# Tail rework of the recommender kernel: part of the last attended sums moved to ScalarE and GpSimd, and the interest bias folded into the first batch-norm shift

A Trainium2 kernel in raw Bass, reviewed for correctness before it was run.

## The reference

~~~python
import numpy as np
import jax
import jax.numpy as jnp
def _softmax(x, axis=-1):
    return jax.nn.softmax(x, axis=axis)
def _gelu(x):
    return jax.nn.gelu(x, approximate=True)
def _silu(x):
    return jax.nn.silu(x)
def _sigmoid(x):
    return jax.nn.sigmoid(x)
def _layernorm(x, axis=-1, eps=1e-05):
    m = jnp.mean(x, axis=axis, keepdims=True)
    v = jnp.var(x, axis=axis, keepdims=True)
    return (x - m) / jnp.sqrt(v + eps)
def _scatter_add(tgt, idx, src, axis=0):
    return tgt.at[idx].add(src)
def _segment_sum(src, seg, n):
    return jax.ops.segment_sum(src, seg, n)
kernel_name = 'mk_rec_standalone_d1_rec_r8_1fd4c3'
def setup_inputs(seed: int=0):
    np.random.seed(seed)
    _w = jnp.asarray
    def _rec_inputs():
        import jax
        import jax.numpy as jnp
        _rk = jax.random.key(seed)
        r_candidate_features = -0.000928989 + 1.00043 * jax.random.normal(jax.random.fold_in(_rk, 1), (512, 128), jnp.float32)
        r_history_features = -7.74141e-05 + 0.99993 * jax.random.normal(jax.random.fold_in(_rk, 2), (512, 200, 128), jnp.float32)
        r_history_length = jax.random.randint(jax.random.fold_in(_rk, 3), (512,), 1, 201, jnp.int32)
        return (r_candidate_features, r_history_features, r_history_length)
    r_candidate_features, r_history_features, r_history_length = _rec_inputs()
    def _L0_rec_setup():
        import jax, jax.numpy as jnp
        import numpy as np
        B, S, F, E, A = (1024, 200, 128, 64, 64)
        H1, H2, H3 = (128, 64, 32)
        EPS = 1e-05
        def _bn(x, g, be, m, v):
            return (x - m) * jax.lax.rsqrt(v + EPS) * g + be
        key = jax.random.key(seed)
        ks = jax.random.split(key, 24)
        w = lambda k, shape: jax.random.normal(k, shape, dtype=jnp.float32) * 0.05
        inp = {'candidate_features': jax.random.normal(ks[0], (B, F), dtype=jnp.float32), 'history_features': jax.random.normal(ks[1], (B, S, F), dtype=jnp.float32), 'history_length': jax.random.randint(ks[2], (B,), 1, S + 1, dtype=jnp.int32), 'Wi': w(ks[3], (F, E)), 'bi': jnp.zeros((E,), jnp.float32), 'Wq': w(ks[4], (E, A)), 'Wk': w(ks[5], (E, A)), 'Wv': w(ks[6], (A,)), 'W1': w(ks[7], (3 * E, H1)), 'b1': jnp.zeros((H1,), jnp.float32), 'g1': jnp.ones((H1,), jnp.float32), 'be1': jnp.zeros((H1,), jnp.float32), 'm1': w(ks[8], (H1,)), 'v1': jax.random.uniform(ks[9], (H1,), jnp.float32, 0.5, 1.5), 'W2': w(ks[10], (H1, H2)), 'b2': jnp.zeros((H2,), jnp.float32), 'g2': jnp.ones((H2,), jnp.float32), 'be2': jnp.zeros((H2,), jnp.float32), 'm2': w(ks[11], (H2,)), 'v2': jax.random.uniform(ks[12], (H2,), jnp.float32, 0.5, 1.5), 'W3': w(ks[13], (H2, H3)), 'b3': jnp.zeros((H3,), jnp.float32), 'g3': jnp.ones((H3,), jnp.float32), 'be3': jnp.zeros((H3,), jnp.float32), 'm3': w(ks[14], (H3,)), 'v3': jax.random.uniform(ks[15], (H3,), jnp.float32, 0.5, 1.5), 'Wo': w(ks[16], (H3, 1)), 'bo': jnp.zeros((1,), jnp.float32)}
        return inp
    _L0_rec_all = _L0_rec_setup()
    _L0_rec_in = {k: v for k, v in _L0_rec_all.items() if k in ('Wi', 'bi', 'Wq', 'Wk', 'Wv', 'W1', 'b1', 'g1', 'be1', 'm1', 'v1', 'W2', 'b2', 'g2', 'be2', 'm2', 'v2', 'W3', 'b3', 'g3', 'be3', 'm3', 'v3', 'Wo', 'bo')}
    del _L0_rec_all
    return {'r_candidate_features': r_candidate_features, 'r_history_features': r_history_features, 'r_history_length': r_history_length, 'L0_rec_Wi': _L0_rec_in['Wi'], 'L0_rec_bi': _L0_rec_in['bi'], 'L0_rec_Wq': _L0_rec_in['Wq'], 'L0_rec_Wk': _L0_rec_in['Wk'], 'L0_rec_Wv': _L0_rec_in['Wv'], 'L0_rec_W1': _L0_rec_in['W1'], 'L0_rec_b1': _L0_rec_in['b1'], 'L0_rec_g1': _L0_rec_in['g1'], 'L0_rec_be1': _L0_rec_in['be1'], 'L0_rec_m1': _L0_rec_in['m1'], 'L0_rec_v1': _L0_rec_in['v1'], 'L0_rec_W2': _L0_rec_in['W2'], 'L0_rec_b2': _L0_rec_in['b2'], 'L0_rec_g2': _L0_rec_in['g2'], 'L0_rec_be2': _L0_rec_in['be2'], 'L0_rec_m2': _L0_rec_in['m2'], 'L0_rec_v2': _L0_rec_in['v2'], 'L0_rec_W3': _L0_rec_in['W3'], 'L0_rec_b3': _L0_rec_in['b3'], 'L0_rec_g3': _L0_rec_in['g3'], 'L0_rec_be3': _L0_rec_in['be3'], 'L0_rec_m3': _L0_rec_in['m3'], 'L0_rec_v3': _L0_rec_in['v3'], 'L0_rec_Wo': _L0_rec_in['Wo'], 'L0_rec_bo': _L0_rec_in['bo']}
def reference(r_candidate_features, r_history_features, r_history_length, L0_rec_Wi, L0_rec_bi, L0_rec_Wq, L0_rec_Wk, L0_rec_Wv, L0_rec_W1, L0_rec_b1, L0_rec_g1, L0_rec_be1, L0_rec_m1, L0_rec_v1, L0_rec_W2, L0_rec_b2, L0_rec_g2, L0_rec_be2, L0_rec_m2, L0_rec_v2, L0_rec_W3, L0_rec_b3, L0_rec_g3, L0_rec_be3, L0_rec_m3, L0_rec_v3, L0_rec_Wo, L0_rec_bo):
    import jax
    import jax.numpy as jnp
    def _L0_rec_ref(candidate_features, history_features, history_length, Wi, bi, Wq, Wk, Wv, W1, b1, g1, be1, m1, v1, W2, b2, g2, be2, m2, v2, W3, b3, g3, be3, m3, v3, Wo, bo):
        import jax, jax.numpy as jnp
        import numpy as np
        B, S, F, E, A = (1024, 200, 128, 64, 64)
        H1, H2, H3 = (128, 64, 32)
        EPS = 1e-05
        def _bn(x, g, be, m, v):
            return (x - m) * jax.lax.rsqrt(v + EPS) * g + be
        cand = candidate_features @ Wi + bi
        hist = history_features @ Wi + bi
        qh = cand @ Wq
        kh = hist @ Wk
        hidden = jax.nn.relu(qh[:, None, :] + kh)
        scores = hidden @ Wv
        seq = jnp.arange(hist.shape[1])
        mask = seq[None, :] < history_length[:, None]
        scores = jnp.where(mask, scores, -1000000000.0)
        attn = jax.nn.softmax(scores, axis=1)
        interest = jnp.einsum('bs,bse->be', attn, hist)
        lens = history_length[:, None].astype(hist.dtype)
        avg = jnp.sum(hist * mask[:, :, None], axis=1) / lens
        x = jnp.concatenate([interest, cand, avg], axis=1)
        x = jax.nn.relu(_bn(x @ W1 + b1, g1, be1, m1, v1))
        x = jax.nn.relu(_bn(x @ W2 + b2, g2, be2, m2, v2))
        x = jax.nn.relu(_bn(x @ W3 + b3, g3, be3, m3, v3))
        logits = x @ Wo + bo
        return jax.nn.sigmoid(logits)[:, 0]
    y = _L0_rec_ref(r_candidate_features, r_history_features, r_history_length, L0_rec_Wi, L0_rec_bi, L0_rec_Wq, L0_rec_Wk, L0_rec_Wv, L0_rec_W1, L0_rec_b1, L0_rec_g1, L0_rec_be1, L0_rec_m1, L0_rec_v1, L0_rec_W2, L0_rec_b2, L0_rec_g2, L0_rec_be2, L0_rec_m2, L0_rec_v2, L0_rec_W3, L0_rec_b3, L0_rec_g3, L0_rec_be3, L0_rec_m3, L0_rec_v3, L0_rec_Wo, L0_rec_bo)
    return y
_drawn_inputs = setup_inputs
def setup_inputs(seed=0):
    import zlib
    import numpy as np
    out = dict(_drawn_inputs(seed))
    spreads = {'L0_rec_bi': (0.0, 0.8),
     'L0_rec_b1': (0.0, 2.0),
     'L0_rec_g1': (1.0, 0.6),
     'L0_rec_be1': (0.0, 0.8),
     'L0_rec_b2': (0.0, 2.0),
     'L0_rec_g2': (1.0, 0.6),
     'L0_rec_be2': (0.0, 2.0),
     'L0_rec_b3': (0.0, 2.0),
     'L0_rec_g3': (1.0, 0.6),
     'L0_rec_be3': (0.0, 2.0)}
    factors = {'r_candidate_features': 8.0,
     'r_history_features': 8.0,
     'L0_rec_Wi': 8.0,
     'L0_rec_Wq': 8.0,
     'L0_rec_Wk': 8.0,
     'L0_rec_Wv': 8.0,
     'L0_rec_W1': 8.0,
     'L0_rec_m1': 37.767,
     'L0_rec_v1': 8.0,
     'L0_rec_W2': 8.0,
     'L0_rec_m2': 64.0,
     'L0_rec_v2': 8.0,
     'L0_rec_W3': 8.0,
     'L0_rec_m3': 64.0,
     'L0_rec_v3': 8.0,
     'L0_rec_Wo': 3.724}
    for name, (base, spread) in spreads.items():
        noise = np.random.default_rng([zlib.crc32(name.encode()), seed]).standard_normal(out[name].shape)
        drawn = base * np.exp(spread * noise) if base else spread * noise
        out[name] = jnp.asarray(drawn.astype(out[name].dtype))
    for name, factor in factors.items():
        out[name] = (out[name] * factor).astype(out[name].dtype)
    return out
~~~

## The kernel before

This version passed the check below.

~~~python
from contextlib import ExitStack
import concourse.bass as bass
from concourse import mybir
F32 = mybir.dt.float32
BF16 = mybir.dt.bfloat16
I32 = mybir.dt.int32
ALU = mybir.AluOpType
ACT = mybir.ActivationFunctionType
USERS, SEQ, FEAT, EMB = 512, 200, 128, 64
HID1, HID2, HID3 = 128, 64, 32
BN_EPS = 1e-05
MASKED = -1e30
HALF = USERS // 2
QUADS = HALF // 2
QCOLS = 2 * SEQ
UNITS = QUADS // 2
SB_QUADS = 8
SB_UNITS = SB_QUADS // 2
UNIT_PAIRS = 4
SUPERBLOCKS = QUADS // SB_QUADS
LAST = SUPERBLOCKS - 1
LOAD_SLOTS = 6
KEPT_SLOTS = 20
HID_SLOTS = 2 * SB_QUADS
DELAY = 7
SCORE_AT = SB_UNITS + 1
WARMUPS = 8
MORE_WARMUPS = 6
GAP_WARMUPS = 4
TAIL_WARMUPS = 6
COPIES = 3
TILE_ROWS = 8
FREE_AT = UNITS - DELAY
PART_UNITS = UNITS - 6
MLP_PARTS = (slice(0, UNIT_PAIRS * PART_UNITS), slice(UNIT_PAIRS * PART_UNITS, HALF))
PARAM_COLS = {}
_at = 0
for _name, _width in (("wi", EMB), ("wiT", FEAT), ("wk2", 2 * EMB), ("wq2", 2 * EMB), ("bi", 1), ("wv", 1),
                      ("keep1", 1), ("keep2", 1), ("row", 1), ("w1", 3 * HID1), ("w2", HID2), ("w3", HID3), ("wo", 1),
                      ("bo", 1), ("b", 3), ("g", 3), ("be", 3), ("m", 3), ("v", 3)):
    PARAM_COLS[_name] = (_at, _width)
    _at += _width
PARAMS = _at
EARLY = PARAM_COLS["w1"][0]
def build(nc, hist_dram, cand_dram, params_dram, lens_dram, out_dram):
    with ExitStack() as ctx:
        def sb(name, shape, dt=F32):
            return ctx.enter_context(nc.sbuf_tensor(name, shape, dt))
        def psum(name, shape):
            return ctx.enter_context(nc.psum_tensor(name, shape, F32))
        def sem(name):
            return ctx.enter_context(nc.semaphore(name))
        params = sb("params", [128, PARAMS])
        def param(name, rows=slice(0, 128)):
            at, width = PARAM_COLS[name]
            return params[rows, at:at + width]
        def key_weights(h):
            at = PARAM_COLS["wk2"][0]
            return params[64 * h:64 * h + 64, at:at + EMB]
        history = sb("history", [128, LOAD_SLOTS, 2, 4, SEQ])
        candT = sb("candT", [128, 2, QUADS, 2])
        row_item = sb("row_item", [128, 2 * TILE_ROWS, EMB])
        warmup = sb("warmup", [128, QCOLS], BF16)
        lens_raw = sb("lens_raw", [128, HALF + SUPERBLOCKS], I32)
        lens = sb("lens", [128, HALF + SUPERBLOCKS])
        pair_len = lens[:, 0:HALF]
        row_len = lens[:, HALF:HALF + SUPERBLOCKS]
        folded = sb("folded", [128, EMB])
        wv_rows = sb("wv_rows", [128, 2, 4, 32])
        cand = sb("cand", [128, HALF])
        query_bias = sb("query_bias", [128, 1])
        query = sb("query", [128, HALF])
        item = sb("item", [128, SEQ])
        spread = sb("spread", [128, 2 * TILE_ROWS, EMB], BF16)
        hidden = sb("hidden", [128, HID_SLOTS, 2, SEQ])
        kept = sb("kept", [128, KEPT_SLOTS, 2, SEQ])
        scratch = sb("scratch", [128, 2, 2, SEQ])
        mask_bias = sb("mask_bias", [128, 2, SEQ])
        scores = sb("scores", [128, 2, SEQ])
        neg_max = sb("neg_max", [128, 2])
        weights = sb("weights", [128, 2, SEQ])
        weight_sum = sb("weight_sum", [128, 2])
        inv_sum = sb("inv_sum", [128, 2])
        part_a = sb("part_a", [128, SEQ], BF16)
        part_b = sb("part_b", [128, SEQ], BF16)
        attn = sb("attn", [128, SEQ])
        rest = sb("rest", [128, SEQ])
        parts = sb("parts", [128, 2, SEQ], BF16)
        hist_sum = sb("hist_sum", [128, HALF])
        attended = sb("attended", [128, HALF])
        interest = sb("interest", [128, HALF])
        average = sb("average", [128, HALF])
        inv_len = sb("inv_len", [128, HALF])
        count = sb("count", [128, HALF])
        bn_scale = sb("bn_scale", [128, 3])
        bn_shift = sb("bn_shift", [128, 3])
        bn_power = sb("bn_power", [128, 3])
        x1 = sb("x1", [HID1, 2, HALF])
        x2 = sb("x2", [HID2, 2, HALF])
        x3 = sb("x3", [HID3, 2, HALF])
        table_loader = sb("table_loader", [1, 1])
        result = sb("result", [1, 2, HALF])
        hist_ps = psum("hist_ps", [128, 2, 512])
        key_ps = psum("key_ps", [128, 2, 512])
        score_ps = psum("score_ps", [128, 2, 512])
        attn_ps = psum("attn_ps", [128, 2, 512])
        w1 = param("w1").rearrange("p (c n) -> p c n", c=3)
        z1 = hist_ps[:, :, 0:HALF]
        z2, z3, z4 = (score_ps[0:n, bank, :].rearrange("p (h n) -> p h n", h=2)
                      for n, bank in ((HID2, 0), (HID3, 0), (1, 1)))
        def attn_banks(unit):
            return key_ps if unit >= FREE_AT and unit % 2 == 1 else attn_ps
        def key_banks(unit):
            return hist_ps if unit == UNITS - 1 else key_ps
        warmup_cleared = sem("warmup_cleared")
        early_landed = sem("early_landed")
        late_landed = sem("late_landed")
        cand_landed = sem("cand_landed")
        lens_landed = sem("lens_landed")
        batch_landed = [sem(f"batch_landed{i}") for i in range(LOAD_SLOTS)]
        first_quad_landed = sem("first_quad_landed")
        item_made = sem("item_made")
        row_item_made = sem("row_item_made")
        spread_made = sem("spread_made")
        wv_steps = sem("wv_steps")
        wv_ready = sem("wv_ready")
        lens_ready = sem("lens_ready")
        folded_product = sem("folded_product")
        folded_ready = sem("folded_ready")
        bias_product = sem("bias_product")
        bias_ready = sem("bias_ready")
        query_product = sem("query_product")
        query_ready = sem("query_ready")
        cand_product = sem("cand_product")
        cand_ready = sem("cand_ready")
        hist_ready = sem("hist_ready")
        masked_summed = sem("masked_summed")
        key_ready = sem("key_ready")
        relu_done = sem("relu_done")
        scored = sem("scored")
        mask_ready = sem("mask_ready")
        max_ready = sem("max_ready")
        exp_done = sem("exp_done")
        inv_ready = sem("inv_ready")
        split_steps = sem("split_steps")
        parts_ready = sem("parts_ready")
        attn_spread = sem("attn_spread")
        attn_summed = sem("attn_summed")
        bn_steps = sem("bn_steps")
        bn_ready = sem("bn_ready")
        count_ready = sem("count_ready")
        inv_len_ready = sem("inv_len_ready")
        mean_steps = sem("mean_steps")
        average_ready = sem("average_ready")
        interest_ready = sem("interest_ready")
        z1_ready = sem("z1_ready")
        x1_ready = sem("x1_ready")
        z2_ready = sem("z2_ready")
        x2_ready = sem("x2_ready")
        z3_ready = sem("z3_ready")
        x3_ready = sem("x3_ready")
        z4_ready = sem("z4_ready")
        result_ready = sem("result_ready")
        result_stored = sem("result_stored")
        block = ctx.enter_context(nc.Block())
        def wait(eng, semaphore, value):
            if value > 0:
                eng.wait_ge(semaphore, value)
        @block.sync
        def _(sp):
            def load(unit):
                wait(sp, hist_ready, 2 * (unit - LOAD_SLOTS + 1))
                slot = unit % LOAD_SLOTS
                sp.dma_start(history[:, slot, :, :, :].rearrange("f h p s -> f (h p s)"),
                             hist_dram[unit, :, :]).then_inc(batch_landed[slot], 16)
            hist_quads = hist_dram[0, :, :].rearrange("f (h p s) -> f h p s", h=2, p=4)
            sp.dma_start(history[:, 0, :, 0:2, :], hist_quads[:, :, 0:2, :]).then_inc(first_quad_landed, 16)
            sp.dma_start(history[:, 0, :, 2:4, :], hist_quads[:, :, 2:4, :]).then_inc(batch_landed[0], 16)
            sp.dma_start(candT[:, :, :, :].rearrange("f h g v -> f (h g v)"), cand_dram).then_inc(cand_landed, 16)
            for unit in range(1, UNITS):
                load(unit)
                if unit == LOAD_SLOTS - 1:
                    sp.dma_start(params[:, EARLY:PARAMS], params_dram[:, EARLY:PARAMS]).then_inc(late_landed, 16)
            sp.wait_ge(result_ready, 2)
            sp.dma_start(out_dram.rearrange("(a n) -> a n", a=1), result[:, :, :].rearrange("a h n -> a (h n)")).then_inc(result_stored, 16)
            sp.wait_ge(result_stored, 16)
        @block.gpsimd
        def _(pool):
            pool.iota(item[:, :], pattern=[[1, SEQ]], base=0, channel_multiplier=0,
                      allow_small_or_imprecise_dtypes=True).then_inc(item_made, 1)
            pool.iota(row_item[:, :, :], pattern=[[1, 2 * TILE_ROWS], [0, EMB]], base=0, channel_multiplier=0,
                      allow_small_or_imprecise_dtypes=True).then_inc(row_item_made, 1)
            pool.memset(wv_rows[:, :, :, :], 0.0).then_inc(wv_steps, 1)
            pool.wait_ge(wv_steps, 1)
            for v in range(2):
                wv_view = wv_rows[:, v, :, :].rearrange("p k (c n) -> p k c n", n=TILE_ROWS)
                for j in range(2):
                    rows = wv_view[64 * j:64 * j + 64, :, 0:COPIES, :]
                    pool.affine_select(out=rows, in_=rows, compare_op=ALU.not_equal, fill=1.0, base=j ^ v,
                                       pattern=[[2, 4], [0, COPIES], [-1, TILE_ROWS]],
                                       channel_multiplier=0).then_inc(wv_steps, 1)
            pool.wait_ge(wv_steps, 5)
            pool.wait_ge(early_landed, 16)
            pool.tensor_scalar(wv_rows[:, :, :, :], wv_rows[:, :, :, :], param("wv"), 1.0, ALU.mult, ALU.mult).then_inc(wv_ready, 1)
            pool.wait_ge(row_item_made, 1)
            pool.tensor_scalar(spread[:, :, :], row_item[:, :, :], param("row"), 1.0,
                               ALU.is_equal, ALU.mult).then_inc(spread_made, 1)
            def mask(j):
                wait(pool, max_ready, j - 1)
                pool.tensor_scalar(mask_bias[:, j % 2, :], item[:, :], row_len[:, j:j + 1], MASKED,
                                   ALU.is_ge, ALU.mult).then_inc(mask_ready, 1)
            def split(j):
                bank = j % 2
                done = 4 * j
                pool.wait_ge(inv_ready, j + 1)
                wait(pool, parts_ready, j)
                pool.tensor_scalar(attn[:, :], weights[:, bank, :], inv_sum[:, bank:bank + 1], 1.0,
                                   ALU.mult, ALU.mult).then_inc(split_steps, 1)
                pool.tensor_scalar(part_a[:, :], weights[:, bank, :], inv_sum[:, bank:bank + 1], param("keep1"),
                                   ALU.mult, ALU.mult).then_inc(split_steps, 1)
                pool.wait_ge(split_steps, done + 2)
                pool.tensor_tensor(rest[:, :], attn[:, :], part_a[:, :], ALU.subtract).then_inc(split_steps, 1)
                pool.wait_ge(split_steps, done + 3)
                pool.tensor_scalar(part_b[:, :], rest[:, :], param("keep2"), 1.0,
                                   ALU.mult, ALU.mult).then_inc(split_steps, 1)
                pool.wait_ge(split_steps, done + 4)
                wait(pool, attn_spread, SB_UNITS * (j - 1))
                pool.tensor_tensor(parts[:, bank, :], rest[:, :], part_b[:, :], ALU.subtract).then_inc(parts_ready, 1)
            pool.wait_ge(lens_ready, 1)
            mask(0)
            mask(1)
            pool.tensor_scalar(count[:, :], pair_len, float(SEQ), 0.0, ALU.min, ALU.max).then_inc(count_ready, 1)
            pool.wait_ge(late_landed, 16)
            pool.memset(bn_power[:, :], -0.5).then_inc(bn_steps, 1)
            pool.tensor_scalar(bn_scale[:, :], param("v"), BN_EPS, None, ALU.add).then_inc(bn_steps, 1)
            pool.tensor_tensor(bn_shift[:, :], param("b"), param("m"), ALU.subtract).then_inc(bn_steps, 1)
            pool.wait_ge(bn_steps, 3)
            pool.tensor_tensor(bn_scale[:, :], bn_scale[:, :], bn_power[:, :], ALU.pow).then_inc(bn_steps, 1)
            pool.wait_ge(bn_steps, 4)
            pool.tensor_tensor(bn_scale[:, :], bn_scale[:, :], param("g"), ALU.mult).then_inc(bn_steps, 1)
            pool.wait_ge(bn_steps, 5)
            pool.tensor_tensor(bn_shift[:, :], bn_shift[:, :], bn_scale[:, :], ALU.mult).then_inc(bn_steps, 1)
            pool.wait_ge(bn_steps, 6)
            pool.tensor_tensor(bn_shift[:, :], bn_shift[:, :], param("be"), ALU.add).then_inc(bn_ready, 1)
            for j in range(LAST):
                split(j)
                if j + 2 <= LAST:
                    mask(j + 2)
        @block.scalar
        def _(act):
            def relu(unit):
                act.wait_ge(key_ready, unit + 1)
                wait(act, scored, unit // SB_UNITS - 1)
                banks = key_banks(unit)
                for at in range(2):
                    g = 2 * unit + at
                    for v in range(2):
                        act.activation(hidden[:, g % HID_SLOTS, v, :], banks[:, v, at * SEQ:(at + 1) * SEQ], ACT.Relu,
                                       bias=query[:, 2 * g + v:2 * g + v + 1]).then_inc(relu_done, 1)
            def exponent(j):
                bank = j % 2
                act.wait_ge(max_ready, j + 1)
                wait(act, parts_ready, j - 1)
                act.activation(weights[:, bank, :], scores[:, bank, :], ACT.Exp, bias=neg_max[:, bank:bank + 1], scale=-1.0,
                               accum_out=weight_sum[:, bank:bank + 1]).then_inc(exp_done, 1)
            def mlp_stage(n, stage):
                pairs = MLP_PARTS[n]
                if stage == 1:
                    act.wait_ge(bn_ready, 1)
                    act.wait_ge(z1_ready, n + 1)
                    act.activation(x1[:, :, pairs], z1[:, :, pairs], ACT.Relu, bias=bn_shift[:, 0:1],
                                   scale=bn_scale[:, 0:1]).then_inc(x1_ready, 1)
                if stage == 2:
                    act.wait_ge(z2_ready, n + 1)
                    act.activation(x2[:, :, pairs], z2[:, :, pairs], ACT.Relu, bias=bn_shift[0:HID2, 1:2],
                                   scale=bn_scale[0:HID2, 1:2]).then_inc(x2_ready, 1)
                if stage == 3:
                    act.wait_ge(z3_ready, n + 1)
                    act.activation(x3[:, :, pairs], z3[:, :, pairs], ACT.Relu, bias=bn_shift[0:HID3, 2:3],
                                   scale=bn_scale[0:HID3, 2:3]).then_inc(x3_ready, 1)
                if stage == 4:
                    act.wait_ge(z4_ready, n + 1)
                    act.activation(result[:, :, pairs], z4[:, :, pairs], ACT.Sigmoid,
                                   bias=param("bo", slice(0, 1))).then_inc(result_ready, 1)
            act.dma_start(params[:, 0:EARLY], params_dram[:, 0:EARLY]).then_inc(early_landed, 16)
            act.dma_start(lens_raw[:, :], lens_dram).then_inc(lens_landed, 16)
            act.wait_ge(bias_product, 1)
            act.activation(query_bias[:, :], attn_ps[:, 1, 0:1], ACT.Copy).then_inc(bias_ready, 1)
            act.wait_ge(query_product, 1)
            act.wait_ge(bias_ready, 1)
            act.activation(query[:, :], attn_ps[:, 0, 0:HALF], ACT.Identity, bias=query_bias[:, 0:1]).then_inc(query_ready, 1)
            act.wait_ge(cand_product, 1)
            act.activation(cand[:, :], score_ps[:, 0, 0:HALF], ACT.Identity, bias=param("bi")).then_inc(cand_ready, 1)
            act.wait_ge(query_ready, 1)
            for unit in range(UNITS):
                j, at = divmod(unit + 1 - SCORE_AT, SB_UNITS)
                if at == 0 and j >= 0:
                    exponent(j)
                relu(unit)
            exponent(LAST)
            act.activation(table_loader[:, :], param("bo", slice(0, 1)), ACT.Sigmoid)
            for stage in range(1, 4):
                mlp_stage(0, stage)
            mlp_stage(1, 1)
            mlp_stage(1, 2)
            mlp_stage(0, 4)
            mlp_stage(1, 3)
            mlp_stage(1, 4)
        @block.tensor
        def _(pe):
            def keep_busy(bank=1):
                pe.matmul(score_ps[:, bank, 0:QCOLS], warmup[:, 0:128], warmup[:, :], start=True, stop=True)
            def queries():
                for name in ("wk2", "wq2"):
                    product = pe.matmul(attn_ps[:, 1, 0:1], param(name, slice(0, EMB)), param("bi", slice(0, EMB)),
                                        start=(name == "wk2"), stop=(name == "wq2"))
                product.then_inc(bias_product, 1)
                pe.wait_ge(cand_landed, 16)
                pe.wait_ge(folded_ready, 1)
                by_column = attn_ps[:, 0, 0:HALF].rearrange("p (g v) -> p g v", v=2)
                for v in range(2):
                    for j in range(2):
                        product = pe.matmul(by_column[64 * j:64 * j + 64, :, v], folded[:, :], candT[:, j ^ v, :, v],
                                            start=True, stop=True)
                product.then_inc(query_product, 1)
                for h in range(2):
                    product = pe.matmul(score_ps[64 * h:64 * h + 64, 0, 0:HALF], param("wi"),
                                        candT[:, h, :, :].rearrange("f g v -> f (g v)"), start=True, stop=True)
                product.then_inc(cand_product, 1)
            def project(g):
                unit, at = divmod(g, 2)
                slot = unit % LOAD_SLOTS
                if g == 0:
                    pe.wait_ge(first_quad_landed, 16)
                elif at == 0 or g == 1:
                    pe.wait_ge(batch_landed[slot], 16 * (unit // LOAD_SLOTS + 1))
                wait(pe, masked_summed, 2 * (g - 1))
                for h in range(2):
                    product = pe.matmul(hist_ps[64 * h:64 * h + 64, g % 2, 0:QCOLS], param("wi"),
                                        history[:, slot, h, 2 * at:2 * at + 2, :].rearrange("f p s -> f (p s)"),
                                        start=True, stop=True)
                product.then_inc(hist_ready, 1)
            def keys(unit):
                first = 2 * unit % KEPT_SLOTS
                pe.wait_ge(masked_summed, 4 * (unit + 1))
                if unit < UNITS - 1:
                    wait(pe, relu_done, 4 * unit)
                banks = key_banks(unit)
                for j in range(2):
                    for h in range(2):
                        product = pe.matmul(banks[64 * j:64 * j + 64, h ^ j, 0:QCOLS], key_weights(h),
                                            kept[64 * h:64 * h + 64, first:first + 2, h ^ j, :], start=True, stop=True)
                product.then_inc(key_ready, 1)
            def score(j, steps=range(SB_UNITS)):
                pe.wait_ge(relu_done, 2 * SB_QUADS * j + UNIT_PAIRS * steps.stop)
                wait(pe, max_ready, j - 1)
                for k in steps:
                    for c in range(4):
                        quad = (SB_QUADS * j + 2 * k + c // 2) % HID_SLOTS
                        product = pe.matmul(score_ps[32 * c:32 * c + 32, j % 2, 0:SEQ], wv_rows[:, c % 2, k, :],
                                            hidden[:, quad, c % 2, :], start=(k == 0), stop=(k == 3))
                if steps.stop == SB_UNITS:
                    product.then_inc(scored, 1)
            def spread_attn(unit):
                j, k = divmod(unit, SB_UNITS)
                if k == 0:
                    pe.wait_ge(parts_ready, j + 1)
                if unit == FREE_AT:
                    pe.wait_ge(relu_done, 4 * (UNITS - 1))
                else:
                    wait(pe, attn_summed, UNIT_PAIRS * (unit - 1 if unit > FREE_AT else unit))
                banks = attn_banks(unit)
                for v in range(2):
                    for at in range(2):
                        rows = slice(64 * at, 64 * at + 64)
                        for h in range(2):
                            product = pe.matmul(banks[64 * h:64 * h + 64, at, v * SEQ:(v + 1) * SEQ],
                                                spread[rows, TILE_ROWS * v + 2 * k + h, :], parts[rows, j % 2, :],
                                                start=True, stop=True)
                product.then_inc(attn_spread, 1)
            def mlp_stage(n, stage):
                pairs = MLP_PARTS[n]
                if stage == 0:
                    pe.wait_ge(late_landed, 16)
                    pe.wait_ge(average_ready, n + 1)
                    for c, x in ((1, cand), (2, average)):
                        for h in range(2):
                            rows = slice(64 * h, 64 * h + 64)
                            pe.matmul(z1[:, h, pairs], w1[rows, c, :], x[rows, pairs],
                                      start=(c == 1), stop=False, skip_group_check=True)
                if stage == 1:
                    pe.wait_ge(interest_ready, n + 1)
                    for h in range(2):
                        rows = slice(64 * h, 64 * h + 64)
                        product = pe.matmul(z1[:, h, pairs], w1[rows, 0, :], interest[rows, pairs],
                                            start=False, stop=True, skip_group_check=True)
                    product.then_inc(z1_ready, 1)
                if stage == 2:
                    pe.wait_ge(x1_ready, n + 1)
                    pe.matmul(z2[:, :, pairs], param("w2"), x1[:, :, pairs], start=True, stop=True).then_inc(z2_ready, 1)
                if stage == 3:
                    pe.wait_ge(x2_ready, n + 1)
                    pe.matmul(z3[:, :, pairs], param("w3", slice(0, HID2)), x2[:, :, pairs],
                              start=True, stop=True).then_inc(z3_ready, 1)
                if stage == 4:
                    pe.wait_ge(max_ready, SUPERBLOCKS)
                    pe.wait_ge(x3_ready, n + 1)
                    pe.matmul(z4[:, :, pairs], param("wo", slice(0, HID3)), x3[:, :, pairs],
                              start=True, stop=True).then_inc(z4_ready, 1)
            pe.wait_ge(warmup_cleared, 1)
            for _ in range(WARMUPS):
                keep_busy()
            pe.wait_ge(early_landed, 16)
            pe.matmul(attn_ps[:, 0, 0:EMB], param("wiT", slice(0, EMB)), param("wq2", slice(0, EMB))[:, 0:EMB],
                      start=True, stop=True).then_inc(folded_product, 1)
            for _ in range(MORE_WARMUPS):
                keep_busy()
            for unit in range(UNITS):
                project(2 * unit)
                if unit == 0:
                    for _ in range(GAP_WARMUPS):
                        keep_busy()
                project(2 * unit + 1)
                if unit == 0:
                    queries()
                j, at = divmod(unit - SCORE_AT, SB_UNITS)
                if at == 0 and j >= 0:
                    if j == 0:
                        pe.wait_ge(wv_ready, 1)
                        pe.wait_ge(cand_ready, 1)
                    score(j)
                if unit >= DELAY:
                    if unit == DELAY:
                        pe.wait_ge(spread_made, 1)
                        pe.wait_ge(query_ready, 1)
                    spread_attn(unit - DELAY)
                if unit >= 1:
                    keys(unit - 1)
            first = UNITS - DELAY
            score(LAST, range(0, 2))
            keys(UNITS - 1)
            spread_attn(first)
            spread_attn(first + 1)
            score(LAST, range(2, SB_UNITS))
            spread_attn(first + 2)
            mlp_stage(0, 0)
            mlp_stage(0, 1)
            pe.wait_ge(max_ready, LAST)
            for _ in range(TAIL_WARMUPS):
                keep_busy((LAST + 1) % 2)
            spread_attn(first + 3)
            spread_attn(first + 4)
            mlp_stage(0, 2)
            spread_attn(first + 5)
            mlp_stage(0, 3)
            spread_attn(first + 6)
            mlp_stage(1, 0)
            mlp_stage(0, 4)
            for stage in range(1, 5):
                mlp_stage(1, stage)
        @block.vector
        def _(dve):
            def masked_sum(g):
                dve.wait_ge(hist_ready, g + 1)
                wait(dve, attn_summed, 2 * (g - KEPT_SLOTS + 1))
                for u in range(2):
                    col = 2 * g + u
                    dve.scalar_tensor_tensor(out=kept[:, g % KEPT_SLOTS, u, :], in0=item[:, :], scalar=pair_len[:, col:col + 1],
                                             in1=hist_ps[:, g % 2, u * SEQ:(u + 1) * SEQ], op0=ALU.is_lt, op1=ALU.mult,
                                             accum_out=hist_sum[:, col:col + 1]).then_inc(masked_summed, 1)
            def attended_sum(unit, pairs=range(UNIT_PAIRS)):
                dve.wait_ge(attn_spread, unit + 1)
                banks = attn_banks(unit)
                for c in pairs:
                    at, v = divmod(c, 2)
                    q = 2 * unit + at
                    col = UNIT_PAIRS * unit + c
                    wait(dve, attn_summed, col - 3)
                    dve.tensor_tensor_reduce(scratch[:, at, v, :], banks[:, at, v * SEQ:(v + 1) * SEQ], kept[:, q % KEPT_SLOTS, v, :],
                                             1.0, 0.0, ALU.mult, ALU.add, attended[:, col:col + 1]).then_inc(attn_summed, 1)
            def maximum(j):
                bank = j % 2
                dve.wait_ge(scored, j + 1)
                dve.wait_ge(mask_ready, j + 1)
                wait(dve, exp_done, j - 1)
                dve.tensor_tensor_reduce(scores[:, bank, :], score_ps[:, bank, 0:SEQ], mask_bias[:, bank, :], -1.0, 3e38,
                                         ALU.add, ALU.min, neg_max[:, bank:bank + 1]).then_inc(max_ready, 1)
            def invert(j):
                bank = j % 2
                dve.wait_ge(exp_done, j + 1)
                dve.reciprocal(inv_sum[:, bank:bank + 1], weight_sum[:, bank:bank + 1]).then_inc(inv_ready, 1)
            def mean(n):
                pairs = MLP_PARTS[n]
                dve.wait_ge(masked_summed, pairs.stop)
                dve.scalar_tensor_tensor(out=average[:, pairs], in0=count[:, pairs], scalar=param("bi"),
                                         in1=hist_sum[:, pairs], op0=ALU.mult, op1=ALU.add).then_inc(mean_steps, 1)
                dve.wait_ge(mean_steps, 1 + n)
                dve.tensor_tensor(average[:, pairs], average[:, pairs], inv_len[:, pairs],
                                  ALU.mult).then_inc(average_ready, 1)
            def store_interest(n):
                pairs = MLP_PARTS[n]
                dve.wait_ge(attn_summed, pairs.stop)
                dve.tensor_scalar(interest[:, pairs], attended[:, pairs], param("bi"), None,
                                  ALU.add).then_inc(interest_ready, 1)
            dve.memset(warmup[:, :], 0.0).then_inc(warmup_cleared, 1)
            dve.wait_ge(folded_product, 1)
            dve.tensor_copy(folded[:, :], attn_ps[:, 0, 0:EMB]).then_inc(folded_ready, 1)
            dve.wait_ge(lens_landed, 16)
            dve.tensor_copy(lens[:, :], lens_raw[:, :]).then_inc(lens_ready, 1)
            dve.wait_ge(lens_ready, 1)
            dve.wait_ge(item_made, 1)
            for unit in range(UNITS):
                masked_sum(2 * unit)
                masked_sum(2 * unit + 1)
                j, at = divmod(unit - SCORE_AT, SB_UNITS)
                if at == 0 and j >= 0:
                    maximum(j)
                if unit >= DELAY:
                    attended_sum(unit - DELAY, (0, 1, 2))
                if at == 0 and j >= 0:
                    invert(j)
                if unit >= DELAY:
                    attended_sum(unit - DELAY, (3,))
                if unit == 3:
                    dve.reciprocal(inv_len[:, :], pair_len).then_inc(inv_len_ready, 1)
                if unit == PART_UNITS + 2:
                    dve.wait_ge(early_landed, 16)
                    dve.wait_ge(count_ready, 1)
                    dve.wait_ge(inv_len_ready, 1)
                    mean(0)
            first = UNITS - DELAY
            attended_sum(first)
            store_interest(0)
            mean(1)
            attended_sum(first + 1)
            maximum(LAST)
            attended_sum(first + 2)
            invert(LAST)
            bank = LAST % 2
            inverse = inv_sum[:, bank:bank + 1]
            done = 4 * LAST
            dve.wait_ge(parts_ready, LAST)
            dve.wait_ge(inv_ready, LAST + 1)
            dve.tensor_scalar(part_a[:, :], weights[:, bank, :], inverse, param("keep1"),
                              ALU.mult, ALU.mult).then_inc(split_steps, 1)
            dve.wait_ge(split_steps, done + 1)
            dve.scalar_tensor_tensor(out=rest[:, :], in0=weights[:, bank, :], scalar=inverse, in1=part_a[:, :],
                                     op0=ALU.mult, op1=ALU.subtract).then_inc(split_steps, 1)
            dve.wait_ge(split_steps, done + 2)
            dve.tensor_scalar(part_b[:, :], rest[:, :], param("keep2"), None, ALU.mult).then_inc(split_steps, 1)
            dve.wait_ge(split_steps, done + 3)
            dve.wait_ge(attn_spread, SB_UNITS * (LAST - 1))
            dve.tensor_tensor(parts[:, bank, :], rest[:, :], part_b[:, :], ALU.subtract).then_inc(parts_ready, 1)
            for unit in range(first + 3, UNITS):
                attended_sum(unit)
            store_interest(1)
def kernel(**inputs):
    import numpy as np
    import concourse.bacc as bacc
    from concourse.bass_utils import run_bass_kernel_spmd
    take = {name: np.ascontiguousarray(value) for name, value in inputs.items()}
    hist = take["r_history_features"].reshape(2, UNITS, 4, SEQ, FEAT).transpose(1, 4, 0, 2, 3)
    hist = np.ascontiguousarray(hist).reshape(UNITS, FEAT, 2 * 4 * SEQ)
    cand = take["r_candidate_features"].reshape(2, QUADS, 2, FEAT).transpose(3, 0, 1, 2)
    cand = np.ascontiguousarray(cand).reshape(FEAT, USERS)
    length = take["r_history_length"]
    lens = np.zeros((128, HALF + SUPERBLOCKS), length.dtype)
    lens[0:64, 0:HALF] = length[0:HALF]
    lens[64:128, 0:HALF] = length[HALF:USERS]
    rows = length.reshape(2, SUPERBLOCKS, SB_UNITS, 2, 2).transpose(3, 4, 2, 0, 1).reshape(4, TILE_ROWS, SUPERBLOCKS)
    row_view = lens[:, HALF:].reshape(4, 32, SUPERBLOCKS)
    for copy in range(COPIES):
        row_view[:, TILE_ROWS * copy:TILE_ROWS * (copy + 1)] = rows
    lens[:, HALF:] = row_view.reshape(128, SUPERBLOCKS)
    params = np.zeros((128, PARAMS), np.float32)
    def put(name, value, column=0, halves=1):
        at = PARAM_COLS[name][0] + column
        value = value.reshape(value.shape[0], -1)
        n, width = value.shape
        for h in range(halves):
            params[64 * h:64 * h + n, at:at + width] = value
    put("wi", take["L0_rec_Wi"])
    put("wiT", take["L0_rec_Wi"].T)
    for name, source in (("wk2", "Wk"), ("wq2", "Wq")):
        for copy in range(2):
            put(name, take[f"L0_rec_{source}"], copy * EMB, halves=2)
    for name, source in (("bi", "bi"), ("wv", "Wv")):
        put(name, take[f"L0_rec_{source}"], halves=2)
    row_copy = np.arange(128) % 32 // TILE_ROWS
    put("keep1", (row_copy >= 1).astype(np.float32))
    put("keep2", (row_copy >= 2).astype(np.float32))
    put("row", np.where(row_copy < COPIES, np.arange(128) // 32 % 2 * TILE_ROWS + np.arange(128) % TILE_ROWS, -1).astype(np.float32))
    for c in range(3):
        put("w1", take["L0_rec_W1"][EMB * c:EMB * (c + 1)], c * HID1, halves=2)
    put("w2", take["L0_rec_W2"])
    put("w3", take["L0_rec_W3"])
    put("wo", take["L0_rec_Wo"])
    put("bo", take["L0_rec_bo"])
    for layer in range(3):
        for name in ("b", "g", "be", "m", "v"):
            put(name, take[f"L0_rec_{name}{layer + 1}"], layer)
    nc = bacc.Bacc("TRN2", target_bir_lowering=False, num_devices=1)
    arrays = {"history_dram": hist, "candidates_dram": cand, "parameters_dram": params, "lengths_dram": lens}
    aps = [nc.dram_tensor(name, a.shape, mybir.dt.from_np(a.dtype), kind="ExternalInput").ap()
           for name, a in arrays.items()]
    out = nc.dram_tensor("probability", (USERS,), F32, kind="ExternalOutput").ap()
    build(nc, *aps, out)
    return run_bass_kernel_spmd(nc, [arrays], core_ids=[0]).results[0]["probability"]
~~~

## The change

The change shortens the end of the kernel, where VectorE is the busiest engine. For units 58 and 61, ScalarE copies the second PSUM bank of spread attention to SBUF, GpSimd multiplies it by the kept history, and ScalarE sums the product into `attended`, so VectorE does only two of the four sums. The item bias is no longer added to an `interest` buffer: a small matmul of the first W1 block with `bi` goes into `bn_shift`, and the MLP reads `attended` directly. The first MLP part now ends at unit 57, its stages are interleaved with the last spreads, and fewer warm-up matmuls are issued.

~~~diff
--- before.py
+++ after.py
@@ -22,17 +22,19 @@
 LOAD_SLOTS = 6
 KEPT_SLOTS = 20
 HID_SLOTS = 2 * SB_QUADS
 DELAY = 7
+FOLD_AT = 5
 SCORE_AT = SB_UNITS + 1
 WARMUPS = 8
-MORE_WARMUPS = 6
-GAP_WARMUPS = 4
-TAIL_WARMUPS = 6
+MORE_WARMUPS = 4
+GAP_WARMUPS = 2
+TAIL_WARMUPS = 2
 COPIES = 3
 TILE_ROWS = 8
 FREE_AT = UNITS - DELAY
-PART_UNITS = UNITS - 6
+HELPED = (UNITS - 6, UNITS - 3)
+PART_UNITS = FREE_AT
 MLP_PARTS = (slice(0, UNIT_PAIRS * PART_UNITS), slice(UNIT_PAIRS * PART_UNITS, HALF))
 PARAM_COLS = {}
 _at = 0
 for _name, _width in (("wi", EMB), ("wiT", FEAT), ("wk2", 2 * EMB), ("wq2", 2 * EMB), ("bi", 1), ("wv", 1),
@@ -87,9 +89,12 @@
         rest = sb("rest", [128, SEQ])
         parts = sb("parts", [128, 2, SEQ], BF16)
         hist_sum = sb("hist_sum", [128, HALF])
         attended = sb("attended", [128, HALF])
-        interest = sb("interest", [128, HALF])
+        help_attn = sb("help_attn", [128, 2, SEQ])
+        help_product = sb("help_product", [128, 2, SEQ])
+        help_out = sb("help_out", [128, 2, SEQ])
+        fold_bias = sb("fold_bias", [128, 1])
         average = sb("average", [128, HALF])
         inv_len = sb("inv_len", [128, HALF])
         count = sb("count", [128, HALF])
         bn_scale = sb("bn_scale", [128, 3])
@@ -145,15 +150,19 @@
         split_steps = sem("split_steps")
         parts_ready = sem("parts_ready")
         attn_spread = sem("attn_spread")
         attn_summed = sem("attn_summed")
+        help_copied = sem("help_copied")
+        help_multiplied = sem("help_multiplied")
+        help_summed = sem("help_summed")
         bn_steps = sem("bn_steps")
         bn_ready = sem("bn_ready")
         count_ready = sem("count_ready")
         inv_len_ready = sem("inv_len_ready")
         mean_steps = sem("mean_steps")
         average_ready = sem("average_ready")
-        interest_ready = sem("interest_ready")
+        fold_product = sem("fold_product")
+        fold_ready = sem("fold_ready")
         z1_ready = sem("z1_ready")
         x1_ready = sem("x1_ready")
         z2_ready = sem("z2_ready")
         x2_ready = sem("x2_ready")
@@ -162,8 +171,12 @@
         z4_ready = sem("z4_ready")
         result_ready = sem("result_ready")
         result_stored = sem("result_stored")
         block = ctx.enter_context(nc.Block())
+        def helped_before(unit):
+            return sum(u < unit for u in HELPED)
+        def sums_before(unit):
+            return UNIT_PAIRS * unit - 2 * helped_before(unit)
         def wait(eng, semaphore, value):
             if value > 0:
                 eng.wait_ge(semaphore, value)
         @block.sync
@@ -225,28 +238,38 @@
                                    ALU.mult, ALU.mult).then_inc(split_steps, 1)
                 pool.wait_ge(split_steps, done + 4)
                 wait(pool, attn_spread, SB_UNITS * (j - 1))
                 pool.tensor_tensor(parts[:, bank, :], rest[:, :], part_b[:, :], ALU.subtract).then_inc(parts_ready, 1)
+            def constants():
+                pool.wait_ge(late_landed, 16)
+                pool.memset(bn_power[:, :], -0.5).then_inc(bn_steps, 1)
+                pool.tensor_scalar(bn_scale[:, :], param("v"), BN_EPS, None, ALU.add).then_inc(bn_steps, 1)
+                pool.tensor_tensor(bn_shift[:, :], param("b"), param("m"), ALU.subtract).then_inc(bn_steps, 1)
+                pool.wait_ge(bn_steps, 3)
+                pool.wait_ge(fold_ready, 1)
+                pool.tensor_tensor(bn_shift[:, 0:1], bn_shift[:, 0:1], fold_bias[:, :], ALU.add).then_inc(bn_steps, 1)
+                pool.tensor_tensor(bn_scale[:, :], bn_scale[:, :], bn_power[:, :], ALU.pow).then_inc(bn_steps, 1)
+                pool.wait_ge(bn_steps, 5)
+                pool.tensor_tensor(bn_scale[:, :], bn_scale[:, :], param("g"), ALU.mult).then_inc(bn_steps, 1)
+                pool.wait_ge(bn_steps, 6)
+                pool.tensor_tensor(bn_shift[:, :], bn_shift[:, :], bn_scale[:, :], ALU.mult).then_inc(bn_steps, 1)
+                pool.wait_ge(bn_steps, 7)
+                pool.tensor_tensor(bn_shift[:, :], bn_shift[:, :], param("be"), ALU.add).then_inc(bn_ready, 1)
             pool.wait_ge(lens_ready, 1)
             mask(0)
             mask(1)
             pool.tensor_scalar(count[:, :], pair_len, float(SEQ), 0.0, ALU.min, ALU.max).then_inc(count_ready, 1)
-            pool.wait_ge(late_landed, 16)
-            pool.memset(bn_power[:, :], -0.5).then_inc(bn_steps, 1)
-            pool.tensor_scalar(bn_scale[:, :], param("v"), BN_EPS, None, ALU.add).then_inc(bn_steps, 1)
-            pool.tensor_tensor(bn_shift[:, :], param("b"), param("m"), ALU.subtract).then_inc(bn_steps, 1)
-            pool.wait_ge(bn_steps, 3)
-            pool.tensor_tensor(bn_scale[:, :], bn_scale[:, :], bn_power[:, :], ALU.pow).then_inc(bn_steps, 1)
-            pool.wait_ge(bn_steps, 4)
-            pool.tensor_tensor(bn_scale[:, :], bn_scale[:, :], param("g"), ALU.mult).then_inc(bn_steps, 1)
-            pool.wait_ge(bn_steps, 5)
-            pool.tensor_tensor(bn_shift[:, :], bn_shift[:, :], bn_scale[:, :], ALU.mult).then_inc(bn_steps, 1)
-            pool.wait_ge(bn_steps, 6)
-            pool.tensor_tensor(bn_shift[:, :], bn_shift[:, :], param("be"), ALU.add).then_inc(bn_ready, 1)
             for j in range(LAST):
                 split(j)
                 if j + 2 <= LAST:
                     mask(j + 2)
+                if j == 1:
+                    constants()
+            for n, unit in enumerate(HELPED):
+                pool.wait_ge(help_copied, n + 1)
+                wait(pool, help_summed, 2 * n)
+                pool.tensor_tensor(help_product[:, :, :], help_attn[:, :, :], kept[:, (2 * unit + 1) % KEPT_SLOTS, :, :],
+                                   ALU.mult).then_inc(help_multiplied, 1)
         @block.scalar
         def _(act):
             def relu(unit):
                 act.wait_ge(key_ready, unit + 1)
@@ -283,8 +306,20 @@
                     act.activation(result[:, :, pairs], z4[:, :, pairs], ACT.Sigmoid,
                                    bias=param("bo", slice(0, 1))).then_inc(result_ready, 1)
             act.dma_start(params[:, 0:EARLY], params_dram[:, 0:EARLY]).then_inc(early_landed, 16)
             act.dma_start(lens_raw[:, :], lens_dram).then_inc(lens_landed, 16)
+            def help_copy(n):
+                unit = HELPED[n]
+                act.wait_ge(attn_spread, unit + 1)
+                wait(act, help_multiplied, n)
+                act.activation(help_attn[:, :, :].rearrange("p v s -> p (v s)"), attn_banks(unit)[:, 1, 0:QCOLS],
+                               ACT.Copy).then_inc(help_copied, 1)
+            def help_sum(n):
+                act.wait_ge(help_multiplied, n + 1)
+                for v in range(2):
+                    col = UNIT_PAIRS * HELPED[n] + 2 + v
+                    act.activation(help_out[:, v, :], help_product[:, v, :], ACT.Copy,
+                                   accum_out=attended[:, col:col + 1]).then_inc(help_summed, 1)
             act.wait_ge(bias_product, 1)
             act.activation(query_bias[:, :], attn_ps[:, 1, 0:1], ACT.Copy).then_inc(bias_ready, 1)
             act.wait_ge(query_product, 1)
             act.wait_ge(bias_ready, 1)
@@ -296,15 +331,23 @@
                 j, at = divmod(unit + 1 - SCORE_AT, SB_UNITS)
                 if at == 0 and j >= 0:
                     exponent(j)
                 relu(unit)
+                if unit == FOLD_AT:
+                    act.wait_ge(fold_product, 1)
+                    act.activation(fold_bias[:, :], attn_ps[:, 1, 0:1], ACT.Copy).then_inc(fold_ready, 1)
+            help_copy(0)
             exponent(LAST)
+            help_sum(0)
+            mlp_stage(0, 1)
             act.activation(table_loader[:, :], param("bo", slice(0, 1)), ACT.Sigmoid)
-            for stage in range(1, 4):
-                mlp_stage(0, stage)
+            mlp_stage(0, 2)
+            help_copy(1)
+            mlp_stage(0, 3)
+            help_sum(1)
+            mlp_stage(0, 4)
             mlp_stage(1, 1)
             mlp_stage(1, 2)
-            mlp_stage(0, 4)
             mlp_stage(1, 3)
             mlp_stage(1, 4)
         @block.tensor
         def _(pe):
@@ -367,9 +410,11 @@
                     pe.wait_ge(parts_ready, j + 1)
                 if unit == FREE_AT:
                     pe.wait_ge(relu_done, 4 * (UNITS - 1))
                 else:
-                    wait(pe, attn_summed, UNIT_PAIRS * (unit - 1 if unit > FREE_AT else unit))
+                    last = unit - 2 if unit > FREE_AT else unit - 1
+                    wait(pe, attn_summed, sums_before(last + 1))
+                    wait(pe, help_copied, helped_before(last + 1))
                 banks = attn_banks(unit)
                 for v in range(2):
                     for at in range(2):
                         rows = slice(64 * at, 64 * at + 64)
@@ -388,12 +433,13 @@
                             rows = slice(64 * h, 64 * h + 64)
                             pe.matmul(z1[:, h, pairs], w1[rows, c, :], x[rows, pairs],
                                       start=(c == 1), stop=False, skip_group_check=True)
                 if stage == 1:
-                    pe.wait_ge(interest_ready, n + 1)
+                    pe.wait_ge(attn_summed, sums_before(pairs.stop // UNIT_PAIRS))
+                    wait(pe, help_summed, 2 * helped_before(pairs.stop // UNIT_PAIRS))
                     for h in range(2):
                         rows = slice(64 * h, 64 * h + 64)
-                        product = pe.matmul(z1[:, h, pairs], w1[rows, 0, :], interest[rows, pairs],
+                        product = pe.matmul(z1[:, h, pairs], w1[rows, 0, :], attended[rows, pairs],
                                             start=False, stop=True, skip_group_check=True)
                     product.then_inc(z1_ready, 1)
                 if stage == 2:
                     pe.wait_ge(x1_ready, n + 1)
@@ -422,8 +468,13 @@
                         keep_busy()
                 project(2 * unit + 1)
                 if unit == 0:
                     queries()
+                if unit == FOLD_AT:
+                    pe.wait_ge(late_landed, 16)
+                    pe.wait_ge(bias_ready, 1)
+                    pe.matmul(attn_ps[:, 1, 0:1], w1[0:EMB, 0, :], param("bi", slice(0, EMB)),
+                              start=True, stop=True).then_inc(fold_product, 1)
                 j, at = divmod(unit - SCORE_AT, SB_UNITS)
                 if at == 0 and j >= 0:
                     if j == 0:
                         pe.wait_ge(wv_ready, 1)
@@ -432,8 +483,9 @@
                 if unit >= DELAY:
                     if unit == DELAY:
                         pe.wait_ge(spread_made, 1)
                         pe.wait_ge(query_ready, 1)
+                        pe.wait_ge(fold_ready, 1)
                     spread_attn(unit - DELAY)
                 if unit >= 1:
                     keys(unit - 1)
             first = UNITS - DELAY
@@ -450,12 +502,12 @@
                 keep_busy((LAST + 1) % 2)
             spread_attn(first + 3)
             spread_attn(first + 4)
             mlp_stage(0, 2)
+            mlp_stage(1, 0)
             spread_attn(first + 5)
             mlp_stage(0, 3)
             spread_attn(first + 6)
-            mlp_stage(1, 0)
             mlp_stage(0, 4)
             for stage in range(1, 5):
                 mlp_stage(1, stage)
         @block.vector
@@ -468,15 +520,18 @@
                     dve.scalar_tensor_tensor(out=kept[:, g % KEPT_SLOTS, u, :], in0=item[:, :], scalar=pair_len[:, col:col + 1],
                                              in1=hist_ps[:, g % 2, u * SEQ:(u + 1) * SEQ], op0=ALU.is_lt, op1=ALU.mult,
                                              accum_out=hist_sum[:, col:col + 1]).then_inc(masked_summed, 1)
             def attended_sum(unit, pairs=range(UNIT_PAIRS)):
+                if unit in HELPED:
+                    pairs = range(2)
                 dve.wait_ge(attn_spread, unit + 1)
                 banks = attn_banks(unit)
                 for c in pairs:
                     at, v = divmod(c, 2)
                     q = 2 * unit + at
                     col = UNIT_PAIRS * unit + c
-                    wait(dve, attn_summed, col - 3)
+                    if unit > 0:
+                        dve.wait_ge(attn_summed, sums_before(unit - 1) + (c + 1 if c < 2 or unit - 1 not in HELPED else 0))
                     dve.tensor_tensor_reduce(scratch[:, at, v, :], banks[:, at, v * SEQ:(v + 1) * SEQ], kept[:, q % KEPT_SLOTS, v, :],
                                              1.0, 0.0, ALU.mult, ALU.add, attended[:, col:col + 1]).then_inc(attn_summed, 1)
             def maximum(j):
                 bank = j % 2
@@ -496,13 +551,8 @@
                                          in1=hist_sum[:, pairs], op0=ALU.mult, op1=ALU.add).then_inc(mean_steps, 1)
                 dve.wait_ge(mean_steps, 1 + n)
                 dve.tensor_tensor(average[:, pairs], average[:, pairs], inv_len[:, pairs],
                                   ALU.mult).then_inc(average_ready, 1)
-            def store_interest(n):
-                pairs = MLP_PARTS[n]
-                dve.wait_ge(attn_summed, pairs.stop)
-                dve.tensor_scalar(interest[:, pairs], attended[:, pairs], param("bi"), None,
-                                  ALU.add).then_inc(interest_ready, 1)
             dve.memset(warmup[:, :], 0.0).then_inc(warmup_cleared, 1)
             dve.wait_ge(folded_product, 1)
             dve.tensor_copy(folded[:, :], attn_ps[:, 0, 0:EMB]).then_inc(folded_ready, 1)
             dve.wait_ge(lens_landed, 16)
@@ -528,22 +578,22 @@
                     dve.wait_ge(count_ready, 1)
                     dve.wait_ge(inv_len_ready, 1)
                     mean(0)
             first = UNITS - DELAY
+            mean(1)
             attended_sum(first)
-            store_interest(0)
-            mean(1)
             attended_sum(first + 1)
             maximum(LAST)
-            attended_sum(first + 2)
+            attended_sum(first + 2, (0, 1, 2))
             invert(LAST)
             bank = LAST % 2
             inverse = inv_sum[:, bank:bank + 1]
             done = 4 * LAST
             dve.wait_ge(parts_ready, LAST)
             dve.wait_ge(inv_ready, LAST + 1)
             dve.tensor_scalar(part_a[:, :], weights[:, bank, :], inverse, param("keep1"),
                               ALU.mult, ALU.mult).then_inc(split_steps, 1)
+            attended_sum(first + 2, (3,))
             dve.wait_ge(split_steps, done + 1)
             dve.scalar_tensor_tensor(out=rest[:, :], in0=weights[:, bank, :], scalar=inverse, in1=part_a[:, :],
                                      op0=ALU.mult, op1=ALU.subtract).then_inc(split_steps, 1)
             dve.wait_ge(split_steps, done + 2)
@@ -552,9 +602,8 @@
             dve.wait_ge(attn_spread, SB_UNITS * (LAST - 1))
             dve.tensor_tensor(parts[:, bank, :], rest[:, :], part_b[:, :], ALU.subtract).then_inc(parts_ready, 1)
             for unit in range(first + 3, UNITS):
                 attended_sum(unit)
-            store_interest(1)
 def kernel(**inputs):
     import numpy as np
     import concourse.bacc as bacc
     from concourse.bass_utils import run_bass_kernel_spmd
~~~

## The check

The check is the build for the chip, then a run in the instruction-level simulator with its race detector on. The run must end, and the outputs must be finite and agree with the reference within bounds. The ways it can end:

A. it passes
B. a data race: two accesses to the same memory (SBUF, PSUM or DRAM) that nothing orders, a PSUM bank conflict among them
C. a semaphore race: a wait that different increments can meet, or an increment or clear that is not ordered with a wait and can change what the wait sees
D. deadlock or hang: instructions wait on each other for ever, whether the build finds the cycle, the simulator stops, or the run times out
E. NaN or inf turns up in an output or on the way
F. wrong values: finite, but they differ from the reference by more than the check allows
G. a read of memory that was never written or still holds another tile's data, or an access out of bounds
H. the build refuses the kernel: no space, an operand or instruction that the hardware rules do not allow, or a check of the builder such as low-precision accumulation
I. the chip stops the program with an error

## The review, before the run

Constants: UNITS 64, FREE_AT = first = 57, HELPED = (58, 61), MLP_PARTS = 0:228 and 228:256.

**attn_summed counts.** VectorE increments four times per unit but twice for 58 and 61, so the totals after units 56 to 63 are 228, 232, 234, 238, 242, 244, 248, 252.
- `spread_attn` waits 228 for unit 58, then 232, 234, 238, 242, 244 for units 59 to 63. Each equals the total after the last user of the same banks.
- `mlp_stage(0, 1)` waits 228. `mlp_stage(1, 1)` waits 252 and help_summed 4, exactly the totals.
- `masked_sum` waits at most 216, below the helped units.

**scratch reuse on VectorE.** Unit 59 waits 233, 234, 232, 232. Its pairs 2 and 3 follow unit 57, whose sums end at 232. Unit 62 waits 243, 244, 242, 242, which covers unit 60's pairs 2 and 3. All are reachable.

**Helper buffers.**
- help_attn: the second copy waits `help_multiplied` 1.
- help_product: GpSimd's second multiply waits `help_summed` 2.
- help_out has no direct wait, but help_sum(1) waits help_multiplied 2, which GpSimd gives only after help_summed 2, so the write-after-write is ordered.
- The kept slots read are 117 % 20 = 17 and 123 % 20 = 3. No later quad reuses them. Their writes are ordered through masked_summed 256, keys(63), attn_spread and help_copied.

**PSUM banks.** In unit 58 ScalarE reads attn_ps bank 1 while VectorE reads bank 0. In unit 61 the same split holds in key_ps. Spreads 60 and 63 also wait `help_copied` 1 and 2. The Trainium skill's PSUM page makes any two engines in one bank and quadrant a collision, and none occurs here.

**hist_ps as z1.** The moved `mlp_stage(1, 0)` restarts both banks with `start=(c == 1)`. It follows mlp_stage(0, 2), which waits x1_ready 1, so ScalarE has read part 0 and its group is closed. Clearing the written bits harms nothing, and nothing restarts these banks before (1, 1). Relu(63) is done by then, through the relu_done 256 wait.

**score_ps as z2, z3, z4.** x2_ready 1 guards z3, and x3_ready 1 precedes (1, 2). Part 1 of z4 follows ScalarE's z4 part 0 read through ScalarE order and x3_ready 2, as before.

**Fold.** The matmul reuses attn_ps[:, 1, 0:1] after bias_ready. ScalarE copies it after relu(5), and spread_attn(0) waits fold_ready. relu(5) needs only keys(5), issued in trip 6, so trip 7 does not deadlock. late_landed is issued before any blocking load.
- bn_steps reaches 3, 5, 6, 7 exactly where waited, all on GpSimd.
- Algebra: (z1 + W1₀ᵀbi + b − m)·scale + be, which is right because the attention weights sum to one.

**Tail deadlock.** ScalarE runs help_copy(0), exponent(15), help_sum(0), (0,1), (0,2), help_copy(1), (0,3), help_sum(1), (0,4).
- help_copy(0) needs spread 58, which needs nothing from ScalarE beyond relu(62).
- Spread 60 needs parts_ready 16, from exponent(15) and invert(15); pair 3 of unit 59 needs only spread 59.
- Spread 61 is issued before mlp (0,2), so help_copy(1) can run; spread 63 then gets help_copied 2.
- help_sum(1) precedes the (1,1) wait. No cycle found.

**Split on VectorE.** split_steps is 60 after GpSimd, then 61, 62, 63. Putting pair 3 between steps does not alter it.

**Other.** mean(0) runs at trip 59, with 240 masked sums issued and 228 needed. attended columns 234, 235, 246, 247 come from ScalarE and the rest from VectorE, so none is unwritten. The new SBUF is 4,804 bytes per partition, far from the limit. The helper arithmetic is fp32.

The least trusted place is `ACT.Copy` with `accum_out` in help_sum. Only Exp used an accumulator output before; the skill's ScalarE table page describes that output as working whichever table is read.

A 88%, B 4%, C 1%, D 2%, E 1%, F 2%, G 1%, H 1%, I 0%
Forecast: A

## The result

The version passed the check. It also gave the right result on a Trainium2 chip.

## Which parts matter

Each of these was run through the same check:

- the change without its part at lines 233 to 306 (from `pool.wait_ge(late_landed, 16)`) of the kernel before: deadlocked ("DeadlockException: Deadlock detected! / simulate(): machine quiescent with 27 timeline(s) still parked — deadlock: /   core 0 I-1006: parked on SemWait { wait: SyncWait { sync_type: semaphore, id: 149, ant_name: Some("fold_ready"), wait_mode: sem_ge_imm, wait_value: Some(1), wait_reg: None }, receive_overhead_ns: 12 }")

## Why

The check shows that the whole holds, and the chip result agrees. The one run with a part left out shows one thing that part carries, the `fold_ready` increment. The rest below is read from code.

**The fold handshake.** On TensorE, the matmul under `if unit == FOLD_AT` writes `attn_ps[:, 1, 0:1]`. Two trips later, at `unit == DELAY`, stands `pe.wait_ge(fold_ready, 1)`, just before `spread_attn(0)` writes that bank. On ScalarE the only increment stands after `relu(5)`: `act.activation(fold_bias[:, :], attn_ps[:, 1, 0:1], ACT.Copy).then_inc(fold_ready, 1)`.

With the GpSimd and ScalarE part removed, that increment is gone and TensorE still waits. The tool reports a park on `fold_ready` with value 1. This was no cycle between engines; the increment did not exist.

Dropping only the wait, with the copy kept, would not have been safe. `parts_ready` 1 descends from `exponent(0)`, which ScalarE runs before `relu(4)`, so it does not order the later fold copy. Spread 0 would have raced with that copy (not run).

**Counts of `attn_summed`.** VectorE does two sums, not four, for units 58 and 61. `sums_before` gives 228, 232, 234, 238, 242, 244, 248 before units 57 to 63, and 252 at the end. Keeping the old `wait(dve, attn_summed, col - 3)` would have hung. Unit 62's first column is 248, so it would wait for 245 when only 244 increments precede it (not run).

**PSUM bank reuse.** Spread 60 rewrites `attn_ps` after unit 58, and spread 63 rewrites `key_ps` after unit 61. Because ScalarE now reads bank 1 there, `attn_summed` alone no longer covers the reads. `wait(pe, help_copied, helped_before(last + 1))` gives 1 and 2 at those places. Without it spread 63 could write bank 1 of `key_ps` while ScalarE was reading it (not run); spread 60 also waits for `parts_ready` 16, which descends from `exponent(15)`, behind `help_copy(0)` on ScalarE. VectorE is restricted to bank 0 by `pairs = range(2)`.

**Tail order.** TensorE issues spread 61, (0,2), (1,0), spread 62, (0,3), spread 63, (0,4). ScalarE issues (0,2), `help_copy(1)`, (0,3), `help_sum(1)`, (0,4). Spread 63 needs the second copy, whose own waits are for spread 61 and the first multiply; ahead of it on ScalarE stands (0,2), whose `z2_ready` TensorE issues before spread 63. Had `help_copy(1)` stood after ScalarE's (0,4), ScalarE would wait for `z4_ready`, which TensorE issues after spread 63, which waits for the copy: a cycle (not run).

**Columns of `attended`.** Part 0 ends at column 228, before the first helped column, 234, so `mlp_stage(0, 1)` needs no `help_summed`. Part 1 waits for 252 and 4, the full totals.

**Numerics.** The masked rows are kept without `bi`, and the attention weights sum to one. So W1₀ᵀ`bi` may be added once to b − m before the scale. On GpSimd that add precedes `pool.wait_ge(bn_steps, 5)`, and the multiply by `bn_scale` comes after it.

The evidence does not test these waits one by one. The left-out run stopped at the first missing increment, so it says nothing about the helper sums, the counts or the tail order.

## On a chip

The version gave the right result on a Trainium2 chip, so what stays open is other timings: no repeat run is shown. Two engines in one bank and quadrant at once raise an error and may corrupt data, by the skill's PSUM page, so safety over all timings rests on the semaphore waits in the code.

## The review in hindsight

The forecast was right. The step that decided it was the recount of every `attn_summed` wait with two increments in units 58 and 61, together with walking the ScalarE tail against TensorE's order.

The fold was closed correctly by "spread_attn(0) waits fold_ready" and by the remark that keys(5), which relu(5) waits for, is issued in trip 6. The left-out run confirms that this wait depends on an increment from that part of the change.

The place named as least trusted, `ACT.Copy` with `accum_out`, held in the simulator and on the chip. The review did not ask whether the `fold_ready` wait was needed beyond `parts_ready`, and the forecast did not require it, since the wait is there. Following `exponent(0)` on ScalarE shows that it is needed.

## What to carry to other kernels

When work moves from one engine to another, recount every wait on the semaphore that the old engine incremented, and add the new reader's semaphore to every wait that guards reuse of the same bank, unless another wait there already covers that read, as `parts_ready` 16 does for spread 60. When a change adds a wait, find the increments that meet it, in whichever stream they stand: the run with that stream's part left out stopped at `fold_ready`. Then list each engine's tail in order and check that every wait's producer is issued without needing something behind the waiter.
